# A change to a kernel

A Trainium2 kernel in raw Bass. Each change is traced through the code before it is run; then its result is given, and at the end why.

## The inputs

From the reference program:

~~~python
kernel_name = 'mk_xattn_seq_d2_seqx_r8_1e7703'
~~~

The reference program's inputs, by name, type and shape:

~~~text
x: float32 [32, 64, 256]
ctx_2048: float32 [32, 64, 256]
mask_Bx1xSxS2_ff0: float32 [32, 1, 64, 64]
L0_xattn_ln1_w: float32 [256]
L0_xattn_ln1_b: float32 [256]
L0_xattn_ln2_w: float32 [256]
L0_xattn_ln2_b: float32 [256]
L0_xattn_maa_x: float32 [256]
L0_xattn_maa_w1: float32 [256, 160]
L0_xattn_maa_w2: float32 [5, 32, 256]
L0_xattn_maa_stack: float32 [1, 5, 256]
L0_xattn_time_decay: float32 [256]
L0_xattn_td_w1: float32 [256, 64]
L0_xattn_td_w2: float32 [64, 256]
L0_xattn_u: float32 [32, 8, 1]
L0_xattn_Wr: float32 [256, 256]
L0_xattn_Wk: float32 [256, 256]
L0_xattn_Wv: float32 [256, 256]
L0_xattn_Wg: float32 [256, 256]
L0_xattn_Wo: float32 [256, 256]
L0_xattn_gn_w: float32 [256]
L0_xattn_gn_b: float32 [256]
L0_xattn_ffn_maa_k: float32 [256]
L0_xattn_ffn_maa_r: float32 [256]
L0_xattn_Wfk: float32 [256, 256]
L0_xattn_Wfr: float32 [256, 256]
L0_xattn_Wfv: float32 [256, 256]
L1_xattn_Wq: float32 [256, 256]
L1_xattn_bq: float32 [256]
L1_xattn_Wk: float32 [256, 64]
L1_xattn_bk: float32 [64]
L1_xattn_Wv: float32 [256, 64]
L1_xattn_bv: float32 [64]
L1_xattn_Wo: float32 [256, 256]
L1_xattn_bo: float32 [256]
L1_xattn_gamma: float32 [256]
L1_xattn_beta: float32 [256]
~~~

## The kernel

This version passes the check below. Parts that the changes do not touch are left out, as marked.

~~~python
import concourse.bass as bass
from concourse import mybir
from contextlib import ExitStack
B, L, E, H, S = 32, 64, 256, 32, 8
P = 128
GB = 8
G = B // GB
T = GB * L
NT = T // P
DM, DD = 32, 64
KVH, GR = 8, 4
NST = 16
WEIGHTS = [("w1", 5 * DM), ("td1", DD), ("Wv", E), ("Wk", E), ("Wr", E), ("Wg", E), ("Wo", E), ("Wfk", E),
           ("Wfr", E), ("Wfv", E), ("Q", E), ("K", E), ("V", KVH * S), ("O", E)]
W_AT, W_ALL = {}, 0
for _n, _w in WEIGHTS:
    W_AT[_n] = (W_ALL, _w)
    W_ALL += _w
W_MIX = W_AT["Wv"][0]
W_FIRST = W_AT["Wo"][0]
VECS = ["ln1_w", "ln1_b", "ln2_w", "ln2_b", "maa_x", "st0", "st1", "st2", "st3", "st4", "decay", "u",
        "gn_w", "gn_b", "fk", "fr", "bq", "bk"]
VI = {n: i for i, n in enumerate(VECS)}
C_ID, C_S, C_SUM, C_CEN, NCONST = 0, 1, 9, 10, 11
C_AVG = NCONST * P
C_SPR = C_AVG + H // 2
C_ALL = C_SPR + 2 * P
NPART, PQ = 3, 32
M_G, M_K, NMASK = 0, 4, 8
NSET = 7
NROW = 3 * E + KVH * S
def xattn_kernel(nc, x, ctxT, srows, s0_in, mask, wpack, w2a, w2b, td2, vecs, consts, ones, masks, rows, out):
    f32 = mybir.dt.float32
    bf16 = mybir.dt.bfloat16
    ALU = mybir.AluOpType
    ACT = mybir.ActivationFunctionType
    AX = mybir.AxisListType
    MUL, ADD, SUB, MAX = ALU.mult, ALU.add, ALU.subtract, ALU.max
    es = ExitStack()
    with es:
        def sb(name, shape):
            return es.enter_context(nc.sbuf_tensor(name, shape, f32))
# ... lines 43 to 53 left out
        onef = sb("onef", [NPART * PQ, 2, P])
        one = es.enter_context(nc.sbuf_tensor("one", [NPART * PQ, 2, P], bf16))
# ... lines 56 to 61 left out
        ct = sb("ct", [P, 2, GB, L])
# ... lines 63 to 67 left out
        xn = sb("xn", [P, NT, E])
        srow = sb("srow", [P, 2, G, 2, GB])
        xs = sb("xs", [P, 2, GB, L + 1])
        sx = sb("sx", [P, 2, GB, L])
        xmx = sb("xmx", [P, 2, GB, L])
# ... lines 73 to 91 left out
        vi = sb("vi", [P, NT, H])
        rg = sb("rg", [P, NT, H])
# ... lines 94 to 101 left out
        x3 = sb("x3", [P, NT, E])
# ... lines 103 to 105 left out
        bank = [es.enter_context(nc.psum_tensor(f"bank{i}", [P, 512], f32)) for i in range(8)]
        def b(i, kind=None):
            if kind == "time":
                return bank[i][:, :].rearrange("p (b l) -> p b l", l=L)
            if kind == "token":
                return bank[i][:, :].rearrange("p (t e) -> p t e", e=E)
            return bank[i][:, :]
        def W(n, kh, a=0, w=None):
            at, width = W_AT[n]
            return Wt[:, kh, at + a:at + a + (width if w is None else w)]
        def vec(n, h):
            return vt[:, h, VI[n]:VI[n] + 1]
        def C(i):
            return Ct[:, i * P:(i + 1) * P]
# ... lines 120 to 122 left out
        vst = [xn[:, :, :].rearrange("p t e -> p (t e)").bitcast(bf16).rearrange("p (q n) -> p q n", n=T),
               xs[:, :, :, :].rearrange("p h b l -> p (h b l)")[:, 0:2 * T].bitcast(bf16).rearrange("p (q n) -> p q n", n=T)]
        def as_time(t):
            return t.rearrange("p (b l) -> p b l", l=L)
        def as_tokens(t):
            return t[:, :, :, :].rearrange("p h b l -> p (h b l)").rearrange("p (t e) -> p t e", e=E)
        def as_tok2(t):
            return t[:, :, :].rearrange("p h n -> p (h n)").rearrange("p (t e) -> p t e", e=E)
        KEY, XA, H1, TD1, TD2, VB, KB, RB, GTB, UB = (
            (2, 3), (0, 1), (0, 1), 2, (3, 0), (1, 2), (3, 0), (1, 2), (3, 0), (1, 2))
        VAL, OTB, VAR, W1B, RGB, SPR, WOB, XB, FKB, FRB, FVB, HTB, QB = (
            6, (4, 5), 7, (4, 5), 7, (6, 7), (4, 5), (6, 7), (4, 5), (6, 7), (4, 5), (6, 7), (4, 5))
        VR, SCB, PTB, OB, RO = (0, 1), (2, 3), (4, 5), 6, 7
        XXX = [(j, h) for h in range(2) for j in (1, 2, 0, 3)] + [(4, 0), (4, 1)]
        BY_DVE = (1, 2)
        def added(n, mine):
            return sum((j in BY_DVE) == mine for j, _ in XXX[:n])
        def sem(n):
            return es.enter_context(nc.semaphore(n))
        ld_x, ld_c, ld_s, ld_m, ld_w, ld_w2, ld_wm, ld_cn, ld_id, ld_one, ld_v, st_out = map(
            sem, "ld_x ld_c ld_s ld_m ld_w ld_w2 ld_wm ld_cn ld_id ld_one ld_v st_out".split())
        d_const, d_set = sem("d_const"), sem("d_set")
        d_bn = [sem(f"d_bn{k}") for k in range(3)]
        d_mv = [sem(f"d_mv{k}") for k in range(3)]
        q_ve = [sem(f"q_ve{k}") for k in range(3)]
# ... lines 148 to 150 left out
        a_xn = [sem(f"a_xn{k}") for k in range(3)]
        p_xT = [sem(f"p_xT{k}") for k in range(2)]
# ... lines 153 to 159 left out
        (p_vr, d_s0, d_a, d_sc, q_pr, p_rd, p_o, a_oc, a_sq) = map(sem, "p_vr d_s0 d_a d_sc q_pr p_rd p_o a_oc a_sq".split())
# ... lines 161 to 164 left out
        (p_s, d_ms, d_mx, q_dx, a_ex, p_pt, a_pt, p_av, d_ri2, d_on, p_ot, a_ot, p_w1, d_x3, q_fg, q_fb) = map(sem, (
            "p_s d_ms d_mx q_dx a_ex p_pt a_pt p_av d_ri2 d_on p_ot a_ot p_w1 d_x3 q_fg q_fb").split())
# ... lines 167 to 169 left out
            def load_x(g):
                sp.dma_start(xt[:, :, :], x[bass.ds(g, 1), :, :, :].rearrange("a p t e -> (a p) t e")).then_inc(ld_x, 16)
            def load_c(g):
                sp.dma_start(ct[:, :, :, :], ctxT[bass.ds(g, 1), :, :, :, :].rearrange("a p h b l -> (a p) h b l")).then_inc(ld_c, 16)
            def load_s(g):
                sp.dma_start(s0t[:, :, :, :], s0_in[bass.ds(g, 1), :, :, :, :].rearrange("a p h b j -> (a p) h b j")).then_inc(ld_s, 16)
            def load_m(g):
                for h in range(2):
                    sp.dma_start(mt[h * L:(h + 1) * L, :, :],
                                 mask[bass.ds(g, 1), :, :, :].rearrange("a l b s -> (a l) b s")).then_inc(ld_m, 16)
            def store(g):
                sp.wait_ge(q_fb, g * NT + NT)
                sp.dma_start(out[bass.ds(g, 1), :, :, :].rearrange("a p t e -> (a p) t e"), x3[:, :, :]).then_inc(st_out, 16)
            def load_h(g):
                sp.dma_start(hid[:, :, :], x[bass.ds(g, 1), :, :, :].rearrange("a p t e -> (a p) t e")).then_inc(ld_h, 16)
            def gather_parts(g):
                sp.wait_ge(d_xm, g * 4 + 4)
                sp.wait_ge(q_xm, g * 6 + 6)
                for i, ready in enumerate((a_hi, a_mid, q_lo)):
                    sp.wait_ge(ready, g * 2 + 2)
                    if i == 0:
                        sp.wait_ge(p_xT[0], g * 2 + 2)
                    for h in range(2):
                        for e in range(2):
                            at = PQ * i + 16 * e
                            sp.dma_start(vst[h][at:at + 16, :, :], part[i][e::2, h * T:(h + 1) * T]).then_inc(ld_vst, 16)
# ... lines 196 to 241 left out
        def _(pool):
            eng = nc.gpsimd
            def rstd(k, g):
                pool.wait_ge(d_mv[k], g * NT + NT)
                if k < 2:
                    pool.wait_ge(a_xn[k], g * NT)
                eng.tensor_tensor(rs[k][:, 0, :], mv[k][:, :, 1], epst[k][:, :], ADD).then_inc(q_ve[k], 1)
                pool.wait_ge(q_ve[k], g + 1)
                eng.tensor_tensor(rs[k][:, 1, :], rs[k][:, 0, :], mhalf[:, :], ALU.pow).then_inc(q_rs[k], 1)
                pool.wait_ge(q_rs[k], g + 1)
                eng.tensor_tensor(rs[k][:, 2, :], rs[k][:, 1, :], mv[k][:, :, 0], MUL).then_inc(q_mr[k], 1)
                pool.wait_ge(q_mr[k], g + 1)
                eng.tensor_tensor(rs[k][:, 3, :], rs[k][:, 2, :], minus[:, :], MUL).then_inc(q_nm[k], 1)
            def add_mixes(g, first, end):
                for n in range(first, end):
                    j, h = XXX[n]
                    if j in BY_DVE:
                        continue
                    pool.wait_ge(d_tj, g * 10 + n + 1)
                    pool.wait_ge(p_g, g * 2)
                    eng.tensor_tensor(xm[j][:, h, :, :], tj[:, n % 2, :, :], xs[:, h, :, 1:L + 1], ADD).then_inc(q_xm, 1)
            def last_part(g):
                pool.wait_ge(q_xm, g * 6 + 6)
                pool.wait_ge(d_xm, g * 4 + 4)
                for h in range(2):
                    pool.wait_ge(a_mid, g * 2 + h + 1)
                    cut = slice(h * T, (h + 1) * T)
                    eng.tensor_tensor(part[2][:, cut], rest[:, h, :], part[1][:, cut], SUB).then_inc(q_lo, 1)
            def read_state(g, t):
                pool.wait_ge(d_sc, g * NST + t + 1)
                if t == 0:
                    pool.wait_ge(a_r, g * 2 + 2)
                    pool.wait_ge(p_rd, g * NST)
                if t >= 2:
                    pool.wait_ge(p_rd, g * NST + t - 1)
                eng.tensor_tensor(pr[:, t % 2, :, :], Sr[:, t % 3, :, :], rT[:, t // 8, :, :], MUL).then_inc(q_pr, 1)
            def less_max(g, t):
                pool.wait_ge(d_mx, g * NST + t + 1)
                if t >= 2:
                    pool.wait_ge(a_ex, g * NST + t - 1)
                eng.tensor_tensor(dx[:, t % 2, :, :], sc[:, t % 2, :, :],
                                  nmx[:, t % 3, :].unsqueeze(2).to_broadcast([P, 8, L]), ADD).then_inc(q_dx, 1)
            def residual(g):
                pool.wait_ge(d_hid, g * 2 + 2)
                pool.wait_ge(p_hT, g * 2 + 2)
                eng.tensor_tensor(hid[:, :, :], hid[:, :, :], rowt[:, 0:E].unsqueeze(1).to_broadcast([P, NT, E]), ADD).then_inc(q_hb, 1)
            def finish(g):
                for t in range(NT):
                    pool.wait_ge(a_xn[2], g * NT + t + 1)
                    eng.tensor_tensor(x3[:, t, :], x3[:, t, :], rowt[:, E:2 * E], MUL).then_inc(q_fg, 1)
                    pool.wait_ge(q_fg, g * NT + t + 1)
                    eng.tensor_tensor(x3[:, t, :], x3[:, t, :], rowt[:, 2 * E:3 * E], ADD).then_inc(q_fb, 1)
            def part_one(a, c, f):
                if f is not None:
                    rstd(2, f)
                if a is not None:
                    add_mixes(a, 0, 6)
                if c is not None:
                    rstd(1, c)
                if a is not None:
                    add_mixes(a, 6, 10)
                    last_part(a)
                    rstd(0, a + 1)
                if f is not None:
                    finish(f)
                if c is not None:
                    residual(c)
            def part_two(r, a):
                for t in range(NST):
                    if r is not None:
                        read_state(r, t)
                    if a is not None:
                        less_max(a, t)
            pool.wait_ge(d_const, NSET)
            pool.wait_ge(ld_v, 64)
            rstd(0, 0)
            part_one(0, None, None)
            part_two(0, None)
            part_one(1, 0, None)
# ... lines 321 to 329 left out
        def _(act):
            eng = nc.scalar
            act.dma_start(Wt[:, :, 0:W_MIX], wpack[:, :, 0:W_MIX]).then_inc(ld_wm, 16)
            act.dma_start(w2at[:, :], w2a).then_inc(ld_w, 16)
            act.dma_start(w2bt[:, :], w2b).then_inc(ld_w, 16)
            act.dma_start(td2t[:, :], td2).then_inc(ld_w, 16)
            act.dma_start(Wt[:, :, W_MIX:W_FIRST], wpack[:, :, W_MIX:W_FIRST]).then_inc(ld_w, 16)
            act.dma_start(Wt[:, :, W_FIRST:W_ALL], wpack[:, :, W_FIRST:W_ALL]).then_inc(ld_w2, 16)
            def norm(k, g, dst, src):
                act.wait_ge(q_nm[k], g + 1)
                for t in range(NT):
                    eng.activation(dst[:, t, :], src[:, t, :], ACT.Identity, bias=rs[k][:, 3, t:t + 1],
                                   scale=rs[k][:, 1, t:t + 1]).then_inc(a_xn[k], 1)
            def affine(k, g, dst, banks):
                for h in range(2):
                    act.wait_ge(p_xT[k], g * 2 + h + 1)
                    eng.activation(dst[:, h, :, 1:L + 1], b(banks[h], "time"), ACT.Identity, bias=vec(f"ln{k + 1}_b", h),
                                   scale=vec(f"ln{k + 1}_w", h)).then_inc(a_xs[k], 1)
            def copies(g, made, sig, banks, dst):
                for h in range(2):
                    act.wait_ge(made, g * 2 + h + 1)
                    eng.activation(dst[:, h, :, :], b(banks[h], "time"), ACT.Copy).then_inc(sig, 1)
            def half_out(g, h):
                act.wait_ge(p_o, g * 2 + h + 1)
                if h == 0:
                    act.wait_ge(p_fv, g * 2)
                eng.activation(oc[:, h, :], b(RO), ACT.Copy).then_inc(a_oc, 1)
                eng.activation(sq[:, h, :], b(RO), ACT.Square).then_inc(a_sq, 1)
            def exps(g, t):
                act.wait_ge(q_dx, g * NST + t + 1)
                if t >= 2:
                    act.wait_ge(p_pt, g * NST + t - 1)
                eng.activation(ex[:, t % 2, :, :], dx[:, t % 2, :, :], ACT.Exp).then_inc(a_ex, 1)
            def probs(g, t):
                act.wait_ge(p_pt, g * NST + t + 1)
                if t >= 2:
                    act.wait_ge(p_av, g * NST + t - 1)
                eng.activation(PTs[:, t % 2, :, :], b(PTB[t % 2], "time"), ACT.Copy).then_inc(a_pt, 1)
            def turned(f):
                for c in range(2):
                    act.wait_ge(p_ot, f * 2 + c + 1)
                    eng.activation(cb[:, :, 4 * c:4 * c + 4, :],
                                   bank[OTB[c]][:, :].rearrange("p (b g l) -> p g b l", b=4, g=2), ACT.Copy).then_inc(a_ot, 1)
            def part_one(a, c, f):
                if c is not None:
                    half_out(c, 1)
                if f is not None:
                    act.wait_ge(p_q, (f + 1) * 2)
                    turned(f)
                if c is not None:
                    act.wait_ge(d_vi, c + 1)
                    act.wait_ge(p_rg, c)
                    eng.activation(rg[:, :, :], vi[:, :, :], ACT.Sqrt).then_inc(a_sd, 1)
                if a is not None:
                    act.wait_ge(d_xm0, a * 2)
                    act.wait_ge(q_xm, a * 6)
                    act.wait_ge(d_xm, a * 4)
                    act.wait_ge(p_vr, a * NST)
                    affine(0, a, xs, XA)
                if c is not None:
                    act.wait_ge(p_s, c * NST)
                    act.wait_ge(p_K, c * 2 + 2)
                    for i in range(4):
                        eng.activation(kd[:, 1, :, i, :], b(KEY[1], "time"), ACT.Identity, bias=kbi[:, 1, i:i + 1],
                                       scale=mk[:, M_K + i:M_K + i + 1]).then_inc(a_kd, 1)
                    act.wait_ge(p_rg, c + 1)
                    if f is not None:
                        act.wait_ge(p_w1, f * 2 + 2)
                    eng.activation(cb[0:H, 0, :, :], bank[RGB][0:H, :].rearrange("p (b l) -> p b l", l=L), ACT.Copy).then_inc(a_rg, 1)
                if a is not None:
                    act.wait_ge(p_h1, a * 2 + 1)
                    act.wait_ge(p_td2, a * 2)
                    eng.activation(h1a[:, :], b(H1[0]), ACT.Tanh).then_inc(a_h1, 1)
                    act.wait_ge(p_h1, a * 2 + 2)
                    eng.activation(h1b[:, :], bank[H1[1]][0:DM, :], ACT.Tanh).then_inc(a_h1, 1)
                if f is not None:
                    norm(2, f, x3, x3)
                if c is not None:
                    act.wait_ge(d_og, c * 2 + 2)
                    norm(1, c, as_tok2(oc), hid)
                if a is not None:
                    act.wait_ge(p_td1, a + 1)
                    act.wait_ge(p_xx, a * 10 + 8)
                    eng.activation(hw, bank[TD1][0:DD, :], ACT.Tanh).then_inc(a_hw, 1)
                if c is not None:
                    affine(1, c, xc, XB)
                if a is not None:
                    act.wait_ge(p_vr, a * NST)
                    act.wait_ge(d_uv, a * 2)
                    for h in range(2):
# ... lines 420 to 423 left out
                        eng.activation(part[0][:, cut], b(VB[h]), ACT.Copy).then_inc(a_hi, 1)
                        eng.activation(vT[:, h, :, :], b(VB[h], "time"), ACT.Copy).then_inc(a_v, 1)
                    act.wait_ge(d_sc, a * NST)
                    for h in range(2):
                        act.wait_ge(p_td2, a * 2 + h + 1)
                        eng.activation(ew[:, h, :, :], b(TD2[h], "time"), ACT.Exp, bias=vec("decay", h)).then_inc(a_ew, 1)
                        act.wait_ge(a_ew, a * 2 + h + 1)
                        eng.activation(wS[:, h, :, 1:L], ew[:, h, :, 0:L - 1], ACT.Exp, scale=-1.0).then_inc(a_w, 1)
                if c is not None:
                    act.wait_ge(d_mixc, c * 4 + 4)
                    for h in range(2):
                        act.wait_ge(p_fk, c * 2 + h + 1)
                        eng.activation(cb[:, h, :, :], b(FKB[h], "time"), ACT.Relu).then_inc(a_rk, 1)
                        act.wait_ge(a_rk, c * 2 + h + 1)
                        eng.activation(cb[:, h, :, :], cb[:, h, :, :], ACT.Square).then_inc(a_kk, 1)
                if a is not None:
                    for h in range(2):
                        act.wait_ge(d_lo, a * 2 + h + 1)
                        eng.activation(part[1][:, h * T:(h + 1) * T], rest[:, h, :], ACT.Copy).then_inc(a_mid, 1)
                    act.wait_ge(d_a, a * NST)
                    act.wait_ge(d_z, a * 2)
                    copies(a, p_k, a_k, KB, kT)
                if c is not None:
# ... lines 447 to 456 left out
                if c is not None:
                    act.wait_ge(p_fv, c * 2 + 2)
                    for h in range(2):
                        act.wait_ge(p_hT, c * 2 + h + 1)
                        eng.activation(cb[:, h, :, :], b(HTB[h], "time"), ACT.Copy).then_inc(a_hT, 1)
                    act.wait_ge(p_s, c * NST)
                    for h in range(2):
# ... lines 464 to 467 left out
            def part_two(r, a):
                for t in range(NST):
                    if a is not None:
                        if t >= 2:
                            probs(a, t - 2)
                        exps(a, t)
                    if r is not None and t == 9:
                        half_out(r, 0)
                        act.wait_ge(p_vr, r * NST + 8)
                        norm(0, r + 1, xn, xt)
                if a is not None:
                    for t in range(NST - 2, NST):
                        probs(a, t)
            act.wait_ge(d_const, NSET)
            act.wait_ge(d_set, 9)
            norm(0, 0, xn, xt)
            part_one(0, None, None)
            part_two(0, None)
            part_one(1, 0, None)
            part_two(1, 0)
# ... lines 488 to 496 left out
        def _(dve):
            eng = nc.vector
            def moments(k, g, src, ready=None):
                for t in range(NT):
                    if ready is not None and t % 2 == 0:
                        dve.wait_ge(ready, g * 2 + t // 2 + 1)
                    eng.bn_stats(stats[k][:, t, :], src[:, t, :]).then_inc(d_bn[k], 1)
                dve.wait_ge(d_bn[k], g * NT + NT)
                if k < 2:
                    dve.wait_ge(q_nm[k], g)
                eng.tensor_copy(marks[:, k:k + 1], stats[k][:, NT - 1, 0:1])
                for t in range(NT):
                    eng.bn_aggr(mv[k][:, t, :], stats[k][:, t, :]).then_inc(d_mv[k], 1)
            def next_moments(g):
                dve.wait_ge(ld_x, g * 16 + 16)
                moments(0, g, xt)
            def shifts(k, g, dst, src, row):
                eng.tensor_copy(src[:, :, :, 0], srow[:, row, bass.ds(g, 1), :, :].rearrange("p a h b -> p (a h) b")).then_inc(d_row[k], 1)
                for h in range(2):
                    dve.wait_ge(a_xs[k], g * 2 + h + 1)
                    dve.wait_ge(d_row[k], g + 1)
                    eng.tensor_tensor(dst[:, h, :, :], src[:, h, :, 0:L], src[:, h, :, 1:L + 1], SUB).then_inc(d_sx[k], 1)
            def mix(k, g, h, dst, shifted, src, name, sig):
                dve.wait_ge(d_sx[k], g * 2 + h + 1)
                eng.scalar_tensor_tensor(dst, shifted[:, h, :, :], vec(name, h), src[:, h, :, 1:L + 1], MUL, ADD).then_inc(sig, 1)
            def scaled_shifts(g, first, end):
                for n in range(first, end):
                    j, h = XXX[n]
                    dve.wait_ge(p_xx, g * 10 + n + 1)
                    if n >= 2:
                        mine = XXX[n - 2][0] in BY_DVE
                        dve.wait_ge(d_xm if mine else q_xm, g * (4 if mine else 6) + added(n - 1, mine))
                    eng.scalar_tensor_tensor(tj[:, n % 2, :, :], b(n % 4, "time"), vec(f"st{j}", h), sx[:, h, :, :],
                                             ADD, MUL).then_inc(d_tj, 1)
                    if j in BY_DVE:
                        dve.wait_ge(d_tj, g * 10 + n + 1)
                        dve.wait_ge(p_g, g * 2)
                        eng.tensor_tensor(xm[j][:, h, :, :], tj[:, n % 2, :, :], xs[:, h, :, 1:L + 1], ADD).then_inc(d_xm, 1)
# ... lines 535 to 539 left out
                eng.tensor_tensor(aS[:, t % 2, :, 1:L], b(t % 2, "time")[:, :, 0:L - 1], kT[:, h, :, 0:L - 1], MUL).then_inc(d_a, 1)
# ... lines 541 to 550 left out
            def maxima(g, t):
# ... lines 552 to 557 left out
                eng.tensor_tensor(sc[:, t % 2, :, :], b(SCB[t % 2], "time"),
                                  mt[:, t // 2, :].unsqueeze(1).to_broadcast([P, 8, L]), ADD).then_inc(d_ms, 1)
                dve.wait_ge(d_ms, n + 1)
                if t >= 3:
                    dve.wait_ge(q_dx, n - 2)
                eng.tensor_reduce(nmx[:, t % 3, :], sc[:, t % 2, :, :], AX.X, MAX, negate=True).then_inc(d_mx, 1)
            def averages(g, t):
                n = g * NST + t
                dve.wait_ge(p_av, n + 1)
                o = bank[OB][:, 0:8 * (S + 1)].rearrange("p (k d) -> p k d", d=S + 1)
                eng.reciprocal(ri2[:, t % 2, :], o[:, :, S]).then_inc(d_ri2, 1)
                dve.wait_ge(d_ri2, n + 1)
                eng.tensor_tensor(On[:, t // 2, t % 2, :, :], o[:, :, 0:S],
                                  ri2[:, t % 2, :].unsqueeze(2).to_broadcast([P, 8, S]), MUL).then_inc(d_on, 1)
            def finish(g):
                dve.wait_ge(ld_c, min_c(g))
                for c in range(2):
                    dve.wait_ge(p_w1, g * 2 + c + 1)
                    dve.wait_ge(q_hb, g + 1)
                    eng.tensor_tensor(x3[:, 2 * c:2 * c + 2, :], b(W1B[c], "token"), hid[:, 2 * c:2 * c + 2, :], ADD).then_inc(d_x3, 1)
                moments(2, g, x3, d_x3)
            def min_c(g):
                return G * 16 if isinstance(g, int) else (g + 2) * 16
            def part_one(a, c, f):
                if c is not None:
                    dve.wait_ge(p_var, c + 1)
                    eng.tensor_scalar(vs[:, :, :], bank[VAR][:, 0:NT * H].rearrange("p (t k) -> p t k", k=H), 1e-5, None, ADD).then_inc(d_vs, 1)
                    dve.wait_ge(d_vs, c + 1)
                    dve.wait_ge(a_sd, c)
                    eng.reciprocal(vi[:, :, :], vs[:, :, :]).then_inc(d_vi, 1)
                if a is not None:
                    dve.wait_ge(p_vr, a * NST)
                    shifts(0, a, sx, xs, 1)
                    dve.wait_ge(p_us, a * 2)
                    dve.wait_ge(a_w, a * 2)
                    for h in range(2):
                        mix(0, a, h, xmx[:, h, :, :], sx, xs, "maa_x", d_xm0)
                if c is not None:
                    dve.wait_ge(p_s, c * NST)
                    dve.wait_ge(p_K, c * 2 + 1)
                    for i in range(4):
                        eng.tensor_scalar(kd[:, 0, :, i, :], b(KEY[0], "time"), mk[:, M_K + i:M_K + i + 1], kbi[:, 0, i:i + 1],
                                          MUL, ADD).then_inc(d_kd, 1)
                if c is not None:
                    dve.wait_ge(p_V, c + 1)
                    for i in range(2):
                        for k in range(2):
                            src = bank[VAL][i * L:(i + 1) * L, 0:NT * KVH * S].rearrange("p (t k x d) -> p t k x d", t=NT, k=4, x=2)
                            bv = rowt[i * L:(i + 1) * L, 3 * E:NROW].rearrange("p (k x d) -> p k x d", k=4, x=2)
                            eng.tensor_tensor(Vd[k * L:(k + 1) * L, i:GB:2, :, k, 0:S], src[:, :, :, k, :],
                                              bv[:, :, k, :].unsqueeze(1).to_broadcast([L, NT, 4, S]), ADD).then_inc(d_V, 1)
                if f is not None:
                    finish(f)
                if c is not None:
                    for h in range(2):
                        dve.wait_ge(p_sp, c * 2 + h + 1)
                        dve.wait_ge(a_oc, c * 2 + h + 1)
                        eng.tensor_tensor(oc[:, h, :], oc[:, h, :], b(SPR[h]), MUL).then_inc(d_t1, 1)
                        dve.wait_ge(d_t1, c * 2 + h + 1)
                        eng.tensor_scalar(oc[:, h, :], oc[:, h, :], gnh[:, h, 0:1], gnh[:, h, 1:2], MUL, ADD).then_inc(d_t2, 1)
                        dve.wait_ge(d_t2, c * 2 + h + 1)
                        eng.tensor_tensor(sq[:, h, :], g2[:, h, :], oc[:, h, :], MUL).then_inc(d_og, 1)
                if a is not None:
                    scaled_shifts(a, 0, 6)
                if c is not None:
                    dve.wait_ge(ld_h, c * 16 + 16)
                    for i in range(2):
                        dve.wait_ge(p_wo, c * 2 + i + 1)
                        eng.tensor_tensor(hid[:, 2 * i:2 * i + 2, :], b(WOB[i], "token"), hid[:, 2 * i:2 * i + 2, :], ADD).then_inc(d_x1, 1)
                    moments(1, c, hid, d_x1)
                if a is not None:
                    scaled_shifts(a, 6, 10)
                if c is not None:
                    shifts(1, c, cb, xc, 0)
                    for h in range(2):
                        mix(1, c, h, oc[:, h, :].rearrange("p (b l) -> p b l", l=L), cb, xc, "fk", d_mixc)
# ... lines 634 to 649 left out
                if c is not None:
                    for i in range(2):
                        dve.wait_ge(a_tr, c * 2 + i + 1)
                        dve.wait_ge(p_fv, c * 2 + i + 1)
                        eng.scalar_tensor_tensor(sq[:, i, :], oc[:, i, :], 1.0, b(FVB[i]), ADD, MUL).then_inc(d_y1, 1)
                        dve.wait_ge(d_y1, c * 2 + i + 1)
                        dve.wait_ge(a_xn[1], c * NT + 2 * i + 2)
                        eng.scalar_tensor_tensor(hid[:, 2 * i:2 * i + 2, :], sq[:, i, :].rearrange("p (t e) -> p t e", e=E), 0.5,
                                                 hid[:, 2 * i:2 * i + 2, :], MUL, ADD).then_inc(d_hid, 1)
                if a is not None:
                    for h in range(2):
                        dve.wait_ge(a_th, a * 2 + h + 1)
                        eng.scalar_tensor_tensor(g2[:, h, :], thg[:, h, :], 1.0, b(GTB[h]), ADD, MUL).then_inc(d_g2, 1)
                    for h in range(2):
                        dve.wait_ge(p_us, a * 2 + h + 1)
# ... lines 665 to 668 left out
            def part_two(r, a):
                for t in range(NST):
                    if a is not None and t >= 4:
                        averages(a, t - 4)
                    if r is not None:
                        recur(r, t)
                    if a is not None:
                        maxima(a, t)
                if a is not None:
                    for t in range(NST - 4, NST):
                        averages(a, t)
            eng.memset(wS[:, :, :, 0], 0.0).then_inc(d_const, 1)
            eng.memset(Vd[:, :, :, :, :], 0.0).then_inc(d_const, 1)
            eng.memset(mhalf[:, :], -0.5).then_inc(d_const, 1)
            eng.memset(minus[:, :], -1.0).then_inc(d_const, 1)
            for k in range(3):
                eng.memset(epst[k][:, :], (1e-5, 1e-5, 1e-6)[k]).then_inc(d_const, 1)
            dve.wait_ge(ld_v, 64)
            dve.wait_ge(d_const, NSET)
            eng.tensor_scalar(qsc[:, :], mk[:, M_G:M_G + 4], float(S) ** -0.5, None, MUL).then_inc(d_set, 1)
            dve.wait_ge(d_set, 1)
            for h in range(2):
                eng.tensor_scalar(qbi[:, h, :], qsc[:, :], vec("bq", h), None, MUL).then_inc(d_set, 1)
                eng.tensor_scalar(kbi[:, h, :], mk[:, M_K:M_K + 4], vec("bk", h), None, MUL).then_inc(d_set, 1)
            eng.tensor_scalar(gnh[:, :, :], vt[:, :, VI["gn_w"]:VI["gn_w"] + 2], 0.5, None, MUL).then_inc(d_set, 1)
            for i in range(2):
                eng.memset(Vd[i * L:(i + 1) * L, :, :, i, S], 1.0).then_inc(d_set, 1)
            dve.wait_ge(ld_one, 16)
            eng.tensor_copy(one[:, :, :], onef[:, :, :]).then_inc(d_set, 1)
            dve.wait_ge(d_set, 9)
            next_moments(0)
            part_one(0, None, None)
            part_two(0, None)
            part_one(1, 0, None)
            part_two(1, 0)
            with dve.Fori(2, G) as g:
                part_one(g, g - 1, g - 2)
                part_two(g, g - 1)
            part_one(None, G - 1, G - 2)
            part_two(None, G - 1)
            dve.wait_ge(st_out, (G - 1) * 16)
            finish(G - 1)
        @block.tensor
        def _(pe):
            mm = nc.tensor.matmul
            def turn(k, g, src, banks, sig):
                for h in range(2):
                    for t in range(NT):
                        i = nc.tensor.transpose(bank[banks[h]][:, t * P:(t + 1) * P], src[:, t, h * P:(h + 1) * P], C(C_ID))
                    i.then_inc(sig, 1)
            def channels(o, lhs, rhs, sig, m=None):
                for kh in range(2):
                    i = mm(o, lhs(kh), rhs(kh), start=(kh == 0), stop=(kh == 1))
                i.then_inc(sig, 1)
            def full(o, name, src, h, sig):
                channels(b(o, "time"), lambda kh: W(name, kh, h * P, P), lambda kh: src[:, kh, :, :], sig)
            def tokens(o, lhs, name, sig):
                for t in range(2):
                    for kh in range(2):
                        i = mm(b(o, "token")[:, t, :], lhs(t, kh), W(name, kh), start=(kh == 0), stop=(kh == 1))
                i.then_inc(sig, 1)
            def small_products(g, first, end):
                for n in range(first, end):
                    j, h = XXX[n]
                    if n >= 4:
                        pe.wait_ge(d_tj, g * 10 + n - 3)
                    q = slice(DM * j, DM * j + DM)
                    w, a = (w2at[q, h * P:h * P + P], h1a[q, :]) if j < 4 else (w2bt[:, h * P:h * P + P], h1b[:, :])
                    mm(b(n % 4), w, a, start=True, stop=True).then_inc(p_xx, 1)
            def spread(g, t):
                if t == 0:
                    pe.wait_ge(d_g2, g * 2 + 2)
                elif t == 1:
                    pe.wait_ge(d_uv, g * 2 + 1)
                else:
                    pe.wait_ge(d_a, g * NST + t - 1)
                if t == 0:
                    pe.wait_ge(ld_vst, g * 192 + 192)
                h, j = divmod(t, 8)
                mm(b(t % 2), one[:, j % 2, :], vst[h][0:NPART * PQ, j // 2, :], start=True, stop=True).then_inc(p_vr, 1)
            def gather(g, t):
                h, j = divmod(t, 8)
                if j == 0:
                    pe.wait_ge(d_uv, g * 2 + h + 1)
                    if h == 0:
                        pe.wait_ge(a_hT, g * 2)
                    else:
                        pe.wait_ge(a_sq, g * 2 + 1)
                    mm(b(RO), C(C_CEN), uv[:, h, :], start=True, stop=False)
                pe.wait_ge(q_pr, g * NST + t + 1)
                i = mm(b(RO, "time"), C(C_S + j), pr[:, t % 2, :, :], start=False, stop=(j == 7))
                i.then_inc(p_rd, 1)
                if j == 7:
                    pe.wait_ge(p_rd, g * NST + t + 1)
                    pe.nop().then_inc(p_o, 1)
            def scores(g, t, r):
                bb, h = divmod(t, 2)
                if t == 0:
                    if r is not None:
                        pe.wait_ge(d_uv, r * 2 + 2)
                        pe.wait_ge(d_g2, r * 2 + 2)
                    pe.wait_ge(a_qd, g * 8 + 8)
                    pe.wait_ge(d_kd, g * 4 + 4)
                    pe.wait_ge(a_kd, g * 4 + 4)
                if t >= 2:
                    pe.wait_ge(d_ms, g * NST + t - 1)
                for i in range(2):
                    m = mm(bank[SCB[t % 2]][:, 256 * i:256 * i + 256], qd[:, h, bb, 2 * i:2 * i + 2, :].rearrange("p g l -> p (g l)"),
                           kd[:, h, bb, :, :].rearrange("p k s -> p (k s)"), start=True, stop=True)
                m.then_inc(p_s, 1)
            def turn_probs(g, t):
                pe.wait_ge(a_ex, g * NST + t + 1)
                if t >= 2:
                    pe.wait_ge(a_pt, g * NST + t - 1)
                for i in range(4):
                    m = nc.tensor.transpose(bank[PTB[t % 2]][:, i * P:(i + 1) * P],
                                            ex[:, t % 2, 2 * i:2 * i + 2, :].rearrange("p k s -> p (k s)"), C(C_ID))
                m.then_inc(p_pt, 1)
            def values(g, t):
                bb, h = divmod(t, 2)
                pe.wait_ge(a_pt, g * NST + t + 1)
                if t == 0:
                    pe.wait_ge(d_V, g * 4 + 4)
                if t >= 1:
                    pe.wait_ge(d_on, g * NST + t)
                for i in range(4):
                    m = mm(bank[OB][:, 18 * i:18 * i + 18], PTs[:, t % 2, 2 * i:2 * i + 2, :].rearrange("p k s -> p (k s)"),
                           Vd[:, bb, 2 * h + i % 2, :, :].rearrange("p x d -> p (x d)"), start=True, stop=True)
                m.then_inc(p_av, 1)
            def turn_output(g):
                pe.wait_ge(a_pt, g * NST + NST)
                pe.wait_ge(d_on, g * NST + NST)
                for c in range(2):
                    for i in range(4):
                        m = nc.tensor.transpose(bank[OTB[c]][:, i * P:(i + 1) * P],
                                                On[:, 4 * c + i, :, :, :].rearrange("p h k d -> p (h k d)"), C(C_ID))
                    m.then_inc(p_ot, 1)
            def project_output(g):
                for c in range(2):
                    pe.wait_ge(a_ot, g * 2 + c + 1)
                    tokens(W1B[c], lambda t, gp: cb[:, gp, 4 * c + 2 * t:4 * c + 2 * t + 2, :].rearrange("p b l -> p (b l)"), "O", p_w1)
            def tok(src, c):
                return lambda t, kh: src[:, kh, (2 * c + t) * P:(2 * c + t + 1) * P]
            def part_one(a, c, f):
                if a is not None:
                    pe.wait_ge(a_xn[0], a * NT + NT)
                    pe.wait_ge(d_a, a * NST)
                    turn(0, a, xn, XA, p_xT[0])
                if c is not None:
                    pe.wait_ge(ld_w2, 16)
                    pe.wait_ge(ld_c, c * 16 + 16)
                    if c is not None and f is not None:
                        pe.wait_ge(d_ms, (f + 1) * NST)
                        pe.wait_ge(d_on, (f + 1) * NST)
                    for h in range(2):
                        channels(b(KEY[h], "time"), lambda kh: W("K", kh, h * P, P), lambda kh: ct[:, kh, :, :], p_K)
                    for t in range(NT):
                        for kh in range(2):
                            i = mm(bank[VAL][:, t * KVH * S:(t + 1) * KVH * S],
# ... lines 828 to 831 left out
                if c is not None:
                    pe.wait_ge(a_sq, c * 2 + 2)
                    for t in range(NT):
                        for h in range(2):
                            at = t * H + h * H // 2
                            i = mm(bank[VAR][:, at:at + H // 2], sq[:, h, t * P:(t + 1) * P], Ct[:, C_AVG:C_AVG + H // 2],
                                   start=True, stop=True)
                    i.then_inc(p_var, 1)
                if f is not None:
                    project_output(f)
                if c is not None:
                    pe.wait_ge(a_sd, c + 1)
                    for t in range(NT):
                        i = nc.tensor.transpose(bank[RGB][0:H, t * P:(t + 1) * P], rg[:, t, :], C(C_ID))
                    i.then_inc(p_rg, 1)
                if a is not None:
                    pe.wait_ge(d_xm0, a * 2 + 2)
                    pe.wait_ge(a_xs[0], a * 2 + 2)
                    if c is None:
                        pe.wait_ge(ld_wm, 16)
                    channels(b(H1[0], "time"), lambda kh: W("w1", kh, 0, P), lambda kh: xmx[:, kh, :, :], p_h1)
                    channels(as_time(bank[H1[1]][0:DM, :]), lambda kh: W("w1", kh, P, DM), lambda kh: xmx[:, kh, :, :], p_h1)
                if c is not None:
                    pe.wait_ge(a_rg, c + 1)
                    pe.wait_ge(d_V, c * 4 + 4)
# ... lines 857 to 867 left out
                if c is not None:
                    pe.wait_ge(d_og, c * 2 + 2)
                    if f is not None:
                        pe.wait_ge(d_x3, f * 2 + 2)
                    for i in range(2):
                        tokens(WOB[i], tok(sq, i), "Wo", p_wo)
                if a is not None:
                    small_products(a, 6, 10)
                    pe.wait_ge(d_xm, a * 4 + 3)
                    pe.wait_ge(d_tj, a * 10 + 7)
                    channels(as_time(bank[TD1][0:DD, :]), lambda kh: W("td1", kh), lambda kh: xm[1][:, kh, :, :], p_td1)
# ... lines 879 to 922 left out
                if a is not None:
                    pe.wait_ge(a_r, a * 2 + 2)
                    for h in range(2):
                        pe.wait_ge(d_z, a * 2 + h + 1)
                        if c is None:
                            pe.wait_ge(ld_cn, 16)
                        mm(b(UB[h], "time"), C(C_SUM), zt[:, h, :, :], start=True, stop=True).then_inc(p_us, 1)
                if c is not None:
                    pe.wait_ge(a_hT, c * 2 + 2)
                    for h in range(2):
                        channels(b(QB[h], "time"), lambda kh: W("Q", kh, h * P, P), lambda kh: cb[:, kh, :, :], p_q)
            def part_two(r, a):
                for t in range(NST + 3):
                    if t < NST:
                        if r is not None:
                            spread(r, t)
                        if a is not None:
                            scores(a, t, r)
                    if r is not None and 2 <= t < NST + 2:
                        gather(r, t - 2)
                    if a is not None and 2 <= t < NST + 2:
                        turn_probs(a, t - 2)
                    if a is not None and t >= 3:
                        values(a, t - 3)
            pe.wait_ge(ld_id, 16)
            part_one(0, None, None)
            part_two(0, None)
            part_one(1, 0, None)
            part_two(1, 0)
# ... lines 952 to 977 left out
    one = np.zeros((NPART, PQ, 2, P), np.float32)
# ... lines 979 to 982 left out
def kernel(**inputs):
# ... lines 984 to 990 left out
    def halves(w):
        return w.reshape(2, P, -1).transpose(1, 0, 2)
# ... lines 993 to 1023 left out
    args = [nc.dram_tensor(k, t.shape, my.dt.from_np(t.dtype), kind="ExternalInput").ap() for k, t in arrays.items()]
    out = nc.dram_tensor("out", (G, P, NT, E), my.dt.from_np(np.dtype("float32")), kind="ExternalOutput").ap()
# ... lines 1026 to 1029 left out
~~~

## The check

Each version is built for the chip and then run in the instruction-level simulator with its race detector on. The run must end, and the outputs must be finite and agree with the reference within bounds. A version can fail by a data race, a semaphore race, a deadlock, NaN or inf, wrong values, a read of memory that it has not written, or a refusal by the build. The simulator fills memory that was never written with NaN and refuses most reads of bytes that still belong to an earlier tile.

## Change 1, to the kernel above

~~~diff
--- before.py
+++ after.py
@@ -141,7 +141,7 @@
             return es.enter_context(nc.semaphore(n))
         ld_x, ld_c, ld_s, ld_m, ld_w, ld_w2, ld_wm, ld_cn, ld_id, ld_one, ld_v, st_out = map(
             sem, "ld_x ld_c ld_s ld_m ld_w ld_w2 ld_wm ld_cn ld_id ld_one ld_v st_out".split())
-        d_const, d_set = sem("d_const"), sem("d_set")
+        d_const, d_set, d_one = sem("d_const"), sem("d_set"), sem("d_one")
         d_bn = [sem(f"d_bn{k}") for k in range(3)]
         d_mv = [sem(f"d_mv{k}") for k in range(3)]
         q_ve = [sem(f"q_ve{k}") for k in range(3)]
@@ -292,14 +292,15 @@
                     pool.wait_ge(q_fg, g * NT + t + 1)
                     eng.tensor_tensor(x3[:, t, :], x3[:, t, :], rowt[:, 2 * E:3 * E], ADD).then_inc(q_fb, 1)
             def part_one(a, c, f):
+                if a is not None:
+                    add_mixes(a, 0, 6)
+                if c is not None:
+                    rstd(1, c)
+                if a is not None:
+                    add_mixes(a, 6, 10)
                 if f is not None:
                     rstd(2, f)
                 if a is not None:
-                    add_mixes(a, 0, 6)
-                if c is not None:
-                    rstd(1, c)
-                if a is not None:
-                    add_mixes(a, 6, 10)
                     last_part(a)
                     rstd(0, a + 1)
                 if f is not None:
@@ -313,8 +314,8 @@
                     if a is not None:
                         less_max(a, t)
             pool.wait_ge(d_const, NSET)
+            rstd(0, 0)
             pool.wait_ge(ld_v, 64)
-            rstd(0, 0)
             part_one(0, None, None)
             part_two(0, None)
             part_one(1, 0, None)
@@ -373,19 +374,19 @@
             def part_one(a, c, f):
                 if c is not None:
                     half_out(c, 1)
-                if f is not None:
-                    act.wait_ge(p_q, (f + 1) * 2)
-                    turned(f)
-                if c is not None:
-                    act.wait_ge(d_vi, c + 1)
-                    act.wait_ge(p_rg, c)
-                    eng.activation(rg[:, :, :], vi[:, :, :], ACT.Sqrt).then_inc(a_sd, 1)
                 if a is not None:
                     act.wait_ge(d_xm0, a * 2)
                     act.wait_ge(q_xm, a * 6)
                     act.wait_ge(d_xm, a * 4)
                     act.wait_ge(p_vr, a * NST)
                     affine(0, a, xs, XA)
+                if f is not None:
+                    act.wait_ge(p_q, (f + 1) * 2)
+                    turned(f)
+                if c is not None:
+                    act.wait_ge(d_vi, c + 1)
+                    act.wait_ge(p_rg, c)
+                    eng.activation(rg[:, :, :], vi[:, :, :], ACT.Sqrt).then_inc(a_sd, 1)
                 if c is not None:
                     act.wait_ge(p_s, c * NST)
                     act.wait_ge(p_K, c * 2 + 2)
@@ -402,8 +403,6 @@
                     eng.activation(h1a[:, :], b(H1[0]), ACT.Tanh).then_inc(a_h1, 1)
                     act.wait_ge(p_h1, a * 2 + 2)
                     eng.activation(h1b[:, :], bank[H1[1]][0:DM, :], ACT.Tanh).then_inc(a_h1, 1)
-                if f is not None:
-                    norm(2, f, x3, x3)
                 if c is not None:
                     act.wait_ge(d_og, c * 2 + 2)
                     norm(1, c, as_tok2(oc), hid)
@@ -440,6 +439,9 @@
                     for h in range(2):
                         act.wait_ge(d_lo, a * 2 + h + 1)
                         eng.activation(part[1][:, h * T:(h + 1) * T], rest[:, h, :], ACT.Copy).then_inc(a_mid, 1)
+                if f is not None:
+                    norm(2, f, x3, x3)
+                if a is not None:
                     act.wait_ge(d_a, a * NST)
                     act.wait_ge(d_z, a * 2)
                     copies(a, p_k, a_k, KB, kT)
@@ -479,8 +481,8 @@
                     for t in range(NST - 2, NST):
                         probs(a, t)
             act.wait_ge(d_const, NSET)
-            act.wait_ge(d_set, 9)
             norm(0, 0, xn, xt)
+            act.wait_ge(d_set, 8)
             part_one(0, None, None)
             part_two(0, None)
             part_one(1, 0, None)
@@ -575,24 +577,22 @@
                     dve.wait_ge(p_w1, g * 2 + c + 1)
                     dve.wait_ge(q_hb, g + 1)
                     eng.tensor_tensor(x3[:, 2 * c:2 * c + 2, :], b(W1B[c], "token"), hid[:, 2 * c:2 * c + 2, :], ADD).then_inc(d_x3, 1)
-                moments(2, g, x3, d_x3)
             def min_c(g):
                 return G * 16 if isinstance(g, int) else (g + 2) * 16
             def part_one(a, c, f):
+                if a is not None:
+                    dve.wait_ge(p_vr, a * NST)
+                    shifts(0, a, sx, xs, 1)
+                    dve.wait_ge(p_us, a * 2)
+                    dve.wait_ge(a_w, a * 2)
+                    for h in range(2):
+                        mix(0, a, h, xmx[:, h, :, :], sx, xs, "maa_x", d_xm0)
                 if c is not None:
                     dve.wait_ge(p_var, c + 1)
                     eng.tensor_scalar(vs[:, :, :], bank[VAR][:, 0:NT * H].rearrange("p (t k) -> p t k", k=H), 1e-5, None, ADD).then_inc(d_vs, 1)
                     dve.wait_ge(d_vs, c + 1)
                     dve.wait_ge(a_sd, c)
                     eng.reciprocal(vi[:, :, :], vs[:, :, :]).then_inc(d_vi, 1)
-                if a is not None:
-                    dve.wait_ge(p_vr, a * NST)
-                    shifts(0, a, sx, xs, 1)
-                    dve.wait_ge(p_us, a * 2)
-                    dve.wait_ge(a_w, a * 2)
-                    for h in range(2):
-                        mix(0, a, h, xmx[:, h, :, :], sx, xs, "maa_x", d_xm0)
-                if c is not None:
                     dve.wait_ge(p_s, c * NST)
                     dve.wait_ge(p_K, c * 2 + 1)
                     for i in range(4):
@@ -613,8 +613,10 @@
                         dve.wait_ge(p_sp, c * 2 + h + 1)
                         dve.wait_ge(a_oc, c * 2 + h + 1)
                         eng.tensor_tensor(oc[:, h, :], oc[:, h, :], b(SPR[h]), MUL).then_inc(d_t1, 1)
+                    for h in range(2):
                         dve.wait_ge(d_t1, c * 2 + h + 1)
                         eng.tensor_scalar(oc[:, h, :], oc[:, h, :], gnh[:, h, 0:1], gnh[:, h, 1:2], MUL, ADD).then_inc(d_t2, 1)
+                    for h in range(2):
                         dve.wait_ge(d_t2, c * 2 + h + 1)
                         eng.tensor_tensor(sq[:, h, :], g2[:, h, :], oc[:, h, :], MUL).then_inc(d_og, 1)
                 if a is not None:
@@ -627,6 +629,8 @@
                     moments(1, c, hid, d_x1)
                 if a is not None:
                     scaled_shifts(a, 6, 10)
+                if f is not None:
+                    moments(2, f, x3, d_x3)
                 if c is not None:
                     shifts(1, c, cb, xc, 0)
                     for h in range(2):
@@ -683,6 +687,7 @@
             eng.memset(minus[:, :], -1.0).then_inc(d_const, 1)
             for k in range(3):
                 eng.memset(epst[k][:, :], (1e-5, 1e-5, 1e-6)[k]).then_inc(d_const, 1)
+            next_moments(0)
             dve.wait_ge(ld_v, 64)
             dve.wait_ge(d_const, NSET)
             eng.tensor_scalar(qsc[:, :], mk[:, M_G:M_G + 4], float(S) ** -0.5, None, MUL).then_inc(d_set, 1)
@@ -693,11 +698,10 @@
             eng.tensor_scalar(gnh[:, :, :], vt[:, :, VI["gn_w"]:VI["gn_w"] + 2], 0.5, None, MUL).then_inc(d_set, 1)
             for i in range(2):
                 eng.memset(Vd[i * L:(i + 1) * L, :, :, i, S], 1.0).then_inc(d_set, 1)
+            dve.wait_ge(d_set, 8)
+            part_one(0, None, None)
             dve.wait_ge(ld_one, 16)
-            eng.tensor_copy(one[:, :, :], onef[:, :, :]).then_inc(d_set, 1)
-            dve.wait_ge(d_set, 9)
-            next_moments(0)
-            part_one(0, None, None)
+            eng.tensor_copy(one[:, :, :], onef[:, :, :]).then_inc(d_one, 1)
             part_two(0, None)
             part_one(1, 0, None)
             part_two(1, 0)
@@ -706,8 +710,8 @@
                 part_two(g, g - 1)
             part_one(None, G - 1, G - 2)
             part_two(None, G - 1)
-            dve.wait_ge(st_out, (G - 1) * 16)
             finish(G - 1)
+            moments(2, G - 1, x3, d_x3)
         @block.tensor
         def _(pe):
             mm = nc.tensor.matmul
@@ -743,6 +747,7 @@
                 else:
                     pe.wait_ge(d_a, g * NST + t - 1)
                 if t == 0:
+                    pe.wait_ge(d_one, 1)
                     pe.wait_ge(ld_vst, g * 192 + 192)
                 h, j = divmod(t, 8)
                 mm(b(t % 2), one[:, j % 2, :], vst[h][0:NPART * PQ, j // 2, :], start=True, stop=True).then_inc(p_vr, 1)
@@ -809,19 +814,21 @@
                     tokens(W1B[c], lambda t, gp: cb[:, gp, 4 * c + 2 * t:4 * c + 2 * t + 2, :].rearrange("p b l -> p (b l)"), "O", p_w1)
             def tok(src, c):
                 return lambda t, kh: src[:, kh, (2 * c + t) * P:(2 * c + t + 1) * P]
+            def turn_input(g):
+                pe.wait_ge(a_xn[0], g * NT + NT)
+                pe.wait_ge(d_a, g * NST)
+                turn(0, g, xn, XA, p_xT[0])
+            def keys(g, h, a):
+                pe.wait_ge(ld_c, g * 16 + 16)
+                if a is None:
+                    pe.wait_ge(ld_w2, 16)
+                else:
+                    pe.wait_ge(d_ms, (a + 1) * NST)
+                channels(b(KEY[h], "time"), lambda kh: W("K", kh, h * P, P), lambda kh: ct[:, kh, :, :], p_K)
             def part_one(a, c, f):
-                if a is not None:
-                    pe.wait_ge(a_xn[0], a * NT + NT)
-                    pe.wait_ge(d_a, a * NST)
-                    turn(0, a, xn, XA, p_xT[0])
-                if c is not None:
-                    pe.wait_ge(ld_w2, 16)
-                    pe.wait_ge(ld_c, c * 16 + 16)
-                    if c is not None and f is not None:
-                        pe.wait_ge(d_ms, (f + 1) * NST)
+                if c is not None:
+                    if f is not None:
                         pe.wait_ge(d_on, (f + 1) * NST)
-                    for h in range(2):
-                        channels(b(KEY[h], "time"), lambda kh: W("K", kh, h * P, P), lambda kh: ct[:, kh, :, :], p_K)
                     for t in range(NT):
                         for kh in range(2):
                             i = mm(bank[VAL][:, t * KVH * S:(t + 1) * KVH * S],
@@ -837,13 +844,6 @@
                             i = mm(bank[VAR][:, at:at + H // 2], sq[:, h, t * P:(t + 1) * P], Ct[:, C_AVG:C_AVG + H // 2],
                                    start=True, stop=True)
                     i.then_inc(p_var, 1)
-                if f is not None:
-                    project_output(f)
-                if c is not None:
-                    pe.wait_ge(a_sd, c + 1)
-                    for t in range(NT):
-                        i = nc.tensor.transpose(bank[RGB][0:H, t * P:(t + 1) * P], rg[:, t, :], C(C_ID))
-                    i.then_inc(p_rg, 1)
                 if a is not None:
                     pe.wait_ge(d_xm0, a * 2 + 2)
                     pe.wait_ge(a_xs[0], a * 2 + 2)
@@ -851,6 +851,13 @@
                         pe.wait_ge(ld_wm, 16)
                     channels(b(H1[0], "time"), lambda kh: W("w1", kh, 0, P), lambda kh: xmx[:, kh, :, :], p_h1)
                     channels(as_time(bank[H1[1]][0:DM, :]), lambda kh: W("w1", kh, P, DM), lambda kh: xmx[:, kh, :, :], p_h1)
+                if f is not None:
+                    project_output(f)
+                if c is not None:
+                    pe.wait_ge(a_sd, c + 1)
+                    for t in range(NT):
+                        i = nc.tensor.transpose(bank[RGB][0:H, t * P:(t + 1) * P], rg[:, t, :], C(C_ID))
+                    i.then_inc(p_rg, 1)
                 if c is not None:
                     pe.wait_ge(a_rg, c + 1)
                     pe.wait_ge(d_V, c * 4 + 4)
@@ -938,6 +945,11 @@
                             spread(r, t)
                         if a is not None:
                             scores(a, t, r)
+                    elif r is not None:
+                        if t == NST:
+                            turn_input(r + 1)
+                        else:
+                            keys(r, t - NST - 1, a)
                     if r is not None and 2 <= t < NST + 2:
                         gather(r, t - 2)
                     if a is not None and 2 <= t < NST + 2:
@@ -945,6 +957,7 @@
                     if a is not None and t >= 3:
                         values(a, t - 3)
             pe.wait_ge(ld_id, 16)
+            turn_input(0)
             part_one(0, None, None)
             part_two(0, None)
             part_one(1, 0, None)
~~~

### Trace

1. The hunks in order:
 - `d_one` is added.
 - Pool `part_one`: `rstd(2, f)` goes after `add_mixes(a, 6, 10)`. In the prologue `rstd(0, 0)` goes before the `ld_v` wait.
 - Act `part_one`: `affine(0, ...)` goes before `turned`/Sqrt, and `norm(2, f, x3, x3)` goes after the `a_mid` copies. The prologue norm precedes `act.wait_ge(d_set, 8)`, which was 9.
 - DVE: `moments(2, ...)` leaves `finish`. The a-block of shifts and mixes goes first, and the `d_t1`/`d_t2`/`d_og` loops are split.
 - DVE prologue: `next_moments(0)` moves up, and the `one` copy goes after `part_one(0, ...)` on `d_one`.
 - DVE tail: `dve.wait_ge(st_out, (G - 1) * 16)` is deleted and moments are added.
 - PE: spread waits for `d_one`. `turn_input` (banks 0,1) and `keys` (banks 2,3) move into `part_two` at t=16, 17, 18. `project_output` and the rg transposes go after the H1 products.

2. Set-up counts. `d_set` gets 1 (qsc) + 4 (qbi, kbi) + 1 (gnh) + 2 (Vd ones) = 8, and both waits say 8. `one` is written before DVE's `part_two(0, None)` and signals `d_one`. PE waits `d_one` 1 before the first spread, while `ld_one` is waited before the copy. Can this starve? DVE `part_one(0, ...)` needs no spread of group 0: `p_vr` is awaited at 0. Closed.

3. Early `rstd(0, 0)` and `norm(0, 0)`. They read `mv[0]`, `epst`, `mhalf`, `minus` and `xt`. Pool waits `d_const` 7 and `d_mv[0]` 4; DVE produced the latter after `ld_x` 16. Act waits `q_nm[0]` 1, which carries both. `affine` needs `vt`, and its `ld_v` order comes through `d_set` 8. Closed.

4. `turn_input(r+1)` at t=16. Does it overwrite a spread result? It waits `d_a` (r+1)*16, after DVE has consumed all sixteen from banks 0,1. Can it hang? PE has issued gathers 0..13 by then, so `p_rd` reaches 14. That is what Pool `read_state(r, 15)` asks for (t-1 = 14). Act runs `norm(0, r+1)` at its t=9, needing `p_o` from gather 7 and `p_vr` 8, both earlier on PE. `averages(a, 11)`, ahead of `recur(r, 15)`, needs `values(a, 11)`, issued at PE t=14. The printed waits make progress; `recur` is partly left out.

5. The last loop trip, g=3, runs `turn_input(4)`, waiting `a_xn[0]` 20. Does anyone produce that? Act's `norm(0, r + 1)` with r=3 is unchanged code and adds 4 to the 16 already there. Its source is Pool `rstd(0, 4)`, also unchanged. The products go to banks 0,1, which the printed tail `part_one(None, 3, 2)` does not use. Harmless.

6. `keys(r, h, a)` at t=17, 18 write banks 2,3, which are SCB. The wait `d_ms` (a+1)*16 covers DVE's last score read. Does `maxima(a, 15)` depend on a later PE instruction? `less_max(a, 13)` needs `a_ex` 12, then `exps(a, 11)` needs `p_pt` 10; PE had turned index 14 by t=16. For r=0, UB[1]=2 and GTB[0]=3 are old readers: `d_uv` 2 is waited at gather 8 and `d_g2` 2 at spread 0. For r=0 `ld_w2` is waited too.
 The V products lose their own `ld_c` wait, but PE waited it in `keys` for the same group. Each c from 0 to 3 gets exactly two `p_K` increments. The SP placement of `load_c` is left out; nothing printed forms a cycle there.

7. Reordered `part_one`. DVE's a-block needs `a_xs[0]`; Act gives it after `half_out(c, 1)` and `p_xT[0]`, already issued by PE. PE's H1 products need `d_xm0`, which DVE's a-block gives ahead of its c-block. Act then waits `p_ot` and `d_vi`, and DVE produces `d_vi` from `p_var`, which PE issues ahead of H1. `project_output` then waits `a_ot`, and rg waits `a_sd`. Progress holds.

8. Moved moments of x3. DVE runs `moments(2, f, ...)` after `scaled_shifts(a, 6, 10)`. Pool reaches `rstd(2, f)` after all its mixes, so neither blocks the other. Act does `a_mid` before `norm(2, f)`, and Pool needs `a_mid` in `last_part`, then `a_xn[2]` in `finish`. No cycle. In the tail, does overwriting `mv[2]` race with Pool's reads for G-2? `finish(G-1)` waits `q_hb` 4, and Pool issues `residual(G-1)` after `finish(G-2)`, whose chain waited `q_mr[2]` and `q_fb`. That part is ordered.

9. Split gn loops: each `d_t1`, `d_t2` and `d_og` count still rises h=0 then h=1, with a wait of c*2+h+1 before each DVE consumer of `d_t1` and `d_t2`, and one of c*2+2 on Act and PE for `d_og`. `sq` was read by the VAR products; `p_var` is waited earlier on DVE. Closed.

10. The deleted `st_out` wait. `store(g)` reads `x3[:, :, :]` by DMA after `q_fb`, signalling only `st_out`. DVE `finish` writes `x3`. What keeps `finish(G-1)`, G=4, behind the read of `store(2)`?
 For f=2, `min_c(2)` is 64, that is `load_c(3)`, so the f+1 load can carry an earlier store's completion. For the final call `min_c(3)` is also 64. That value was already met before `finish(2)` wrote x3, hence before `store(2)` was issued. It cannot prove anything about `store(2)`.

11. The remaining waits in `finish(3)` are `p_w1` 7 and 8, and `q_hb` 4. `p_w1` comes from `project_output` after `a_ot`, behind attention work over `On` and `cb`. `q_hb` comes from `residual(3)`, behind `d_hid` and `p_hT`. Pool's own order puts `q_fb` 12 before `q_hb` 4, which orders the start condition of the store, not its completion. The Trainium skill's DMA page says the completion semaphore is the ordering a kernel author has; no printed line on this chain waits `st_out`. DVE also never waits `st_out` itself now: the deleted line was its only one.

12. Could unseen lines supply it? SP's main program and the Act, PE and Pool tails are left out. An SP wait on `st_out` reaches DVE only through a later load, and no load that DVE waits for in group 3 is shown to follow `store(2)`. The diff adds no such wait elsewhere. So the x3 write of group 3 and the DMA read of group 2 have no printed order.

13. Weighing. The moved queues show no cycle, and bank reuse is covered. The surviving fault is the write-after-read on `x3` between `store(G-2)` and DVE's `finish(G-1)`. It lies late in the run, and values would likely be right in time, so the race detector is the expected reporter. The forecast is a data race; the remaining doubt is an unseen ordering in the tails.

Verdict before the run: it fails with a data race (chance of passing: 13 in 100).

### Result

The version failed with a data race.

~~~text
RaceCondition: Single-core race (core 0)
WRITE(x3) without proper synchronization with prior op READ(x3) that updates st_out to 48, but this WRITE only waited on st_out >= 32. The prior op is SDMA packets on HWDGE queue of SP (qSPDynamicHW) engines 0,1,2,3,4,5,6,7,8,9,10,11,12,13,14,15 (#82 on engine 0).
Prior Instruction I-208 :  SP DMACopy wait:S[q_fb]>=12 out=[dt.float32@out_set+262144:[[1024, 128], [1, 1024]]] in=[dt.float32@x3_set:[[1024, 128], [1, 1024]]] queue=qSPDynamicHW mode=Copy oob_is_err=True cce_op=AluOpType.bypass single_packet=False ant_dge_precooked=True  update:S[st_out]+=16
Current Instruction I-3163 : DVE TensorTensor wait:S[q_hb]>=4 out=[dt.float32@x3_set:[[1024, 128], [1, 512]]] in=[dt.float32@bank4_set:[[512, 128], [1, 512]], dt.float32@hid_set:[[1024, 128], [1, 512]]] op=AluOpType.add  update:S[d_x3]++1
~~~

## Trying a fix

Step 10 found it: deleting `dve.wait_ge(st_out, (G - 1) * 16)` leaves `finish(G - 1)` (I-3163, `q_hb` 4) unordered after the read by `store(2)` (I-208, `q_fb` 12), whose completion takes `st_out` to 48. DVE's inherited order covers only 32. The wait for 48 must return there.

~~~diff
--- before.py
+++ after.py
@@ -711,4 +711,5 @@
             part_one(None, G - 1, G - 2)
             part_two(None, G - 1)
+            dve.wait_ge(st_out, (G - 1) * 16)
             finish(G - 1)
             moments(2, G - 1, x3, d_x3)
~~~

Three stores give `st_out` 48, so the wait puts both halves of the last `x3` write after the whole read. `store(2)` needs only `q_fb` 12 from group 2, and `store(3)` needs `x3` from this very `finish`, so neither a deadlock nor an early count should follow. The moved moments and the left-out tails could still hide a second fault in the last few instructions, but the message came very late in the run, which makes passing likely. Chance of passing: 93 in 100.

The patched version passed the check.

The run confirms that the restored wait for `st_out` 48 orders the last write of `x3`, and that no second fault followed in the simulator; the patched version was not run on a chip. The patch cures the fault and takes back only the deleted line. It gives up any overlap of `finish(G - 1)` with the end of `store(2)`. That `store(2)` can complete during this wait rested on SP's left-out program, and the pass bears it out.

## Why change 1 failed

The rule that decides the case is in the Trainium skill on DMA: the completion semaphore is the ordering a kernel author has. Before the change, the deleted wait was what protected the last rewrite of `x3`. The ordering is equally absent on a chip; attention work lies between the store's start and the write, so damage there needs a late DMA.

The trace in hindsight. The forecast was right, and steps 10 and 11 decided it: they found that the load count of the last call was already met before the store was issued, and that DVE waits `st_out` in no other printed line.

Step 8 is false in "whose chain waited `q_mr[2]` and `q_fb`": Pool's `finish` waits `a_xn[2]` and `q_fg`; only `store` among the printed lines waits `q_fb`. The ordering of `mv[2]` stands through `q_mr[2]`.

Steps 4, 6 and 12 leaned on left-out lines (`recur`, SP's program, the tails). The first result settles step 12's doubt for this pair. The patched version's pass settles, for the simulator, the moved PE, Act and DVE work.

To carry over. When a change deletes a wait on a store's completion semaphore before a buffer is rewritten, check that the rewrite is still ordered after that completion, for example by a wait for at least that count on the rewriting engine or by one on another engine whose order reaches the rewrite. A load count that was already met before the store was issued cannot stand in for it, particularly in the last group.
